# A change to a kernel

A Trainium2 kernel in raw Bass for eight cores. Each change is traced through the code before it is run; then its result is given, and at the end why.

## The inputs

From the reference program:

~~~python
kernel_name = 'mk_decoder_preln_d1_seqx_r8_8889a7'
~~~

The reference program's inputs, by name, type and shape, before any split over the cores:

~~~text
x: float32 [8, 256, 256]
ctx_2048: float32 [8, 1601, 256]
L0_attn_Wq: float32 [256, 2048]
L0_attn_Wk: float32 [256, 512]
L0_attn_Wv: float32 [256, 512]
L0_attn_Wo: float32 [2048, 256]
L0_xattn_q_w: float32 [256, 256]
L0_xattn_q_b: float32 [256]
L0_xattn_k_w: float32 [256, 256]
L0_xattn_k_b: float32 [256]
L0_xattn_v_w: float32 [256, 256]
L0_xattn_v_b: float32 [256]
L0_xattn_k_img_w: float32 [256, 256]
L0_xattn_k_img_b: float32 [256]
L0_xattn_v_img_w: float32 [256, 256]
L0_xattn_v_img_b: float32 [256]
L0_xattn_o_w: float32 [256, 256]
L0_xattn_o_b: float32 [256]
L0_xattn_norm_q_w: float32 [256]
L0_xattn_norm_k_w: float32 [256]
L0_xattn_norm_k_img_w: float32 [256]
L0_ffn_Wr: float32 [256, 8]
L0_ffn_Wg: float32 [8, 256, 256]
L0_ffn_Wu: float32 [8, 256, 256]
L0_ffn_Wd: float32 [8, 256, 256]
~~~

## The kernel

This version passes the check below. Parts that the changes do not touch are left out, as marked.

~~~python
import concourse.bass as bass
from concourse import mybir
from contextlib import ExitStack
F32 = mybir.dt.float32
BF16 = mybir.dt.bfloat16
F32R = mybir.dt.float32r
I32 = mybir.dt.int32
ALU = mybir.AluOpType
ACT = mybir.ActivationFunctionType
X_AXIS = mybir.AxisListType.X
P = 128
CORES, S, D = 8, 256, 256
NT = S // P
FT = D // P
LN_EPS, RMS_EPS = 1e-5, 1e-6
HQ, HKV, HD, WIN = 16, 4, 128, 64
NBLK = S // WIN
NSTEP = NBLK * 2
P_RING = 4
NH, XD = 16, 16
N_TXT, N_IMG = 1344, 257
NKEY = N_TXT + N_IMG
KT_TILES = -(-NKEY // P)
LAST = NKEY - (KT_TILES - 1) * P
MIX = N_TXT // P
HALF = N_TXT - MIX * P
NG = 4
GH = NH // NG
PHASES = [(g, qt) for qt in range(NT) for g in range(NG)]
NPH = len(PHASES)
NPAIR = NPH // 2
PSTEPS = -(-KT_TILES // 2)
XSTEP = NPH * PSTEPS
PARTS = [(0, 0), (1, 0), (2, 0), (0, 1), (1, 1), (0, 2), (1, 2)]
QSLOT = [(0, 3), (3, 5), (5, 7)]
NPART = len(PARTS)
KROWS = XD * NPART
XROWS = KROWS + 2
TOPROW = XD * (NPART - 1)
MAXN = N_TXT // 3
MAX_CHUNKS = [(0, MAXN), (MAXN, MAXN), (2 * MAXN, MAXN), (N_TXT, N_IMG)]
NCHK = len(MAX_CHUNKS)
NO_SCORE = -3e38
XP_RING = 3
KW_RING = 3
CHUNKS = [(0, 2), (2, 4), (4, 6), (6, 8), (8, 10), (10, 11), (11, 13)]
NCH = len(CHUNKS)
NORM_BATCHES = [(0, 6), (6, 13)]
VW = XD + 1
E, F = 8, 256
W_OWN = 4
W_RAW = 2
NEWTON = 3
def kinds_of(t):
    return [(0, 0, P)] if t < MIX else [(0, 0, HALF), (1, HALF, P)] if t == MIX else [(1, 0, key_count(t))]
def chunk_of(t):
    return next((j, t - t0) for j, (t0, t1) in enumerate(CHUNKS) if t0 <= t < t1)
def v_slots(t):
    return (t,) if t < MIX else (MIX, MIX + 1) if t == MIX else (t + 1,)
def key_count(t):
    return LAST if t == KT_TILES - 1 else P
def chunk_keys(j):
    return CHUNKS[j][0] * P, min(CHUNKS[j][1] * P, NKEY)
def key_kinds(j):
    k0, k1 = chunk_keys(j)
    return [(w, max(k0, a), min(k1, b)) for w, a, b in ((0, 0, N_TXT), (1, N_TXT, NKEY)) if max(k0, a) < min(k1, b)]
EARLY = 3
def maxima(ph):
    return [("mx", ph, h, c) for h in range(GH) for c in range(NCHK)]
def step_tiles(s):
    i = s % PSTEPS
    return range(2 * i, min(2 * i + 2, KT_TILES))
FRONT = [(("ak", 0), 0), (("ak", 1), 1), (("aq", 0), 1), (("aq", 1), 1), (("ak", 2), 1), (("ak", 3), 2), (("vt", 0), 1), (("vt", 1), 0),
         (("aq", 2), 1), (("aq", 3), 2), (("aq", 4), 1), (("kind",), 0), (("aq", 5), 1), (("aq", 6), 0), (("aq", 7), 0)]
class Context:
    def __init__(self):
        self.made, self.squared = 0, 0
        self.after = [(6, g) for g in ([("kr", 0)], [], [("sc", 0)], [("kt", 0), ("sc", 1), ("ks", 0)],
                                       [("kp", 0), ("kt", 1), ("sc", 2), ("ks", 1)], [("kp", 1), ("kt", 2), ("ks", 2)])]
        self.after += [(13, g) for g in ([("kr", 1), ("kp", 2)], [], [("sc", 3)], [("kt", 3), ("sc", 4)],
                                         [("ks", 3), ("kt", 4), ("sc", 5)], [("ks", 4), ("kt", 5), ("kp", 3), ("sc", 6)],
                                         [("ks", 5), ("kt", 6), ("kp", 4)], [("ks", 6), ("kp", 5)],
                                         [("kp", 6), ("krow",)] + [("kd", g) for g in range(NG)])]
    def product(self):
        t = self.made
        self.made += 1
        j, i = chunk_of(t)
        last = t + 1 == CHUNKS[j][1]
        return [("kv", t)] + self.squares(t) + ([("ct", j + 2)] if last and j + 2 < NCH else [])
    def squares(self, until):
        out = [("sq", t) for t in range(self.squared, until)]
        self.squared = until
        return out
    def next(self):
        if not self.after or self.after[0][0] > self.made:
            return []
        need, group = self.after.pop(0)
        return (self.squares(need) if self.squared < need else []) + group
def schedule():
    context = Context()
    ev = [("ln",), ("ct", 0)] + context.product() + [("xt",), ("ct", 1)]
    for e, keys in FRONT:
        for _ in range(keys):
            ev += context.product()
        ev += [e] + context.next()
    early = maxima(0)
    def some(n):
        return [early.pop(0) for _ in range(min(n, len(early)))]
    behind = {3: [("o", 0, 0), ("o", 0, 1)], 4: [("o", 0, 2), ("o", 0, 3), ("x1", 0)], 5: [("xa", 0), ("xT", 0)], 6: [("q", 0), ("qsq", 0)],
              7: [("qr", 0)]}
    for i in range(-2, NSTEP):
        ev += [("n", i)] if i >= 0 else []
        ev += [("s", i + 2)] if i + 2 < NSTEP else []
        ev += [("v", i - 1)] if i == 4 else []
        ev += [("e", i + 1)] if 0 <= i + 1 < NSTEP else []
        ev += [("t", i)] if i >= 0 else []
        ev += [("v", i - 1)] if i >= 1 and i != 4 else []
        ev += context.next() + behind.get(i, [])
    while context.after:
        ev += context.next()
    ev += [("v", NSTEP - 1), ("o", 1, 0), ("qx", 0, 0)] + some(4) + [("o", 1, 1)] + some(4) + [("qx", 0, 1), ("o", 1, 2)] + some(len(early))
    ev += [("mred", 0), ("o", 1, 3), ("mpost", 0)] + maxima(1)[:EARLY] + [("x1", 1), ("wd", 0), ("wd", 1), ("wrd",)]
    mid = {s: [] for s in range(XSTEP)}
    end = {s: [] for s in range(XSTEP + 1)}
    for ph in range(1, NPH):
        s0, s1 = max(0, PSTEPS * (ph - 1) - 2), PSTEPS * ph - 2
        units = maxima(ph)[EARLY if ph == 1 else 0:]
        for i, e in enumerate(units):
            at, part = divmod(i * (s1 - s0) * 3 // len(units), 3)
            (mid if part == 0 else end)[s0 + at].append(e)
        end[s1 - 1] += [("mred", ph)]
        end[s1] += [("mpost", ph)]
    for at, steps in ((1, [("qx", 0, 2)]), (2, [("xa", 1)]), (3, [("xT", 1), ("xb", 0)]), (4, [("q", 1), ("qsq", 1)]), (6, [("qx", 0, 3), ("xb", 1)]),
                      (8, [("qr", 1)])):
        end[at] += steps
    for g in range(NG):
        end[11 + 2 * g] += [("qx", 1, g)]
    for o in range(NPAIR - 1):
        mid[2 * PSTEPS * (o + 1) + 2] += [("otr", o)]
    for at, steps in ((31, [("atr", 0)]), (32, [("oproj", 0), ("ln3", 0)]), (36, [("ln3a", 0)]), (37, [("cT", 0)])):
        end[at] += steps
    for e, at in ((0, 9), (1, 18), (2, 26), (3, 34), (4, 43), (5, 48)):
        end[at] += [("ws", e), ("wd", e + W_RAW)]
    end[48] += [("wr",)]
    for s in range(XSTEP):
        ev += [("st", s)] + mid[s]
        if s:
            ev += [("pv", s - 1)]
        if s and s % (2 * PSTEPS) == 0:
            ev += [("oev", s // (2 * PSTEPS) - 1)]
        ev += end[s]
    ev += [("pv", XSTEP - 1), ("oev", NPAIR - 1), ("warm", 0, 3), ("otr", NPAIR - 1), ("warm", 0, 6), ("atr", 1), ("warm", 0, 2),
           ("oproj", 1), ("warm", 0, 18), ("ln3", 1), ("cT", 1), ("warm", 0, 3)]
    ev += [("gu", 0), ("router",), ("hi", 0), ("gates",)]
    for e in range(1, E - 1):
        ev += [("gu", e)] + ([("dn", e - 1)] if e < E - 2 else []) + [("hi", e)] + ([("ws", e + W_OWN + 1)] if e <= 2 else [])
    ev += [("gu", E - 1), ("dn", E - 3), ("hi", E - 1), ("dn", E - 2)] + [("dl", t) for t in range(NT)]
    return ev
SCHEDULE = schedule()
MISC1 = dict.fromkeys(("ct", "kv", "kt", "xT", "q", "qx", "mx"), (6, 7))
MISC3 = dict.fromkeys(("mx", "mpost", "xT", "q", "qx", "otr", "atr", "oproj", "cT"), (4, 5, 7))
BANKS = [MISC1 | dict.fromkeys(("xt", "ak", "aq", "vt", "v"), (4, 5)) | {"s": (0, 1), "t": (2, 3)},
         MISC1 | {"v": (4,), "o": (5,), "s": (0, 1), "t": (2, 3), "mx": (0, 1, 2, 3)},
         MISC3 | {"st": (0, 2), "gu": (0, 2), "router": (7,), "dn": (4, 5), "dl": (5, 0)}]
O_BANK = 6
def bank_uses():
    used, turn, place, stretch, before = [0] * 8, {}, {}, 0, None
# ... lines 168 to 172 left out
        banks = BANKS[stretch].get(e[0])
        if banks and e not in place:
# ... lines 175 to 180 left out
PLACE, USED_BEFORE = bank_uses()
def decoder_layer(nc, a, out):
    ctx = ExitStack()
    with ctx:
        def sb(name, shape, dt=F32, stack=ctx):
            return stack.enter_context(nc.sbuf_tensor(name, shape, dt))
        def sem(name):
            return ctx.enter_context(nc.semaphore(name))
        X = sb("X", [P, NT, D])
# ... lines 190 to 202 left out
        Vc = sb("Vc", [P, KT_TILES + 1, NH, VW])
        with ExitStack() as sk:
            ks01_made = sb("ks01_made", [P, 4 * NKEY], stack=sk)
            ks23_wq = sb("ks23_wq", [P, 4 * NKEY], stack=sk)
        w3p = []
        for i in range(2):
            w3p += [sb(f"w3p{W_OWN + 2 * i + k}", [P, 2, 3, FT, F], F32R) for k in range(2)]
            sb(f"w3p_rest{i}", [P, 4 * NKEY - 4 * 3 * FT * F])
        KS = [m[:, :].bitcast(BF16).rearrange("p (g h n) -> p g h n", g=2, h=4) for m in (ks01_made, ks23_wq)]
        QS = sb("QS", [P, NG, 4, S], BF16)
        xq_w = sb("xq_w", [P, FT, D])
        xq_b = sb("xq_b", [P, D])
        norm_q = sb("norm_q", [P, D])
        xn = sb("xn", [P, NT, D])
        qraw = sb("qraw", [P, NT, D])
        qres = xn
        qparts = sb("qparts", [P, NT, NH, XROWS], BF16)
        qpart = qparts[:, :, :, 0:KROWS].rearrange("p u h (i d) -> p u h i d", d=XD)
        sumsq_q = sb("sumsq_q", [P, NT])
        q_rstd = sb("q_rstd", [P, NT])
        xmax = sb("xmax", [P, NPH, GH, 2, NCHK - 1])
        junk = sb("junk", [P, D])
        with ExitStack() as sa:
            XT = sb("XT", [P, FT, S], stack=sa)
            xT = XT
            made = ks01_made
            at = [k * FT * 2 * D for k in range(6)]
# ... lines 230 to 233 left out
            XN = made[:, at[5]:at[5] + NT * D].rearrange("p (t n) -> p t n", t=NT)
# ... lines 235 to 239 left out
            VT = wv_vt[:, FT * HKV * HD:].rearrange("p (h n) -> p h n", h=HKV)
            kw = wv_vt[:, 0:KW_RING * FT * 2 * P].rearrange("p (r f n) -> p r f n", r=KW_RING, f=FT)
            wo = sb("wo", [P, HQ, D], stack=sa)
            QT = sb("QT", [P, NBLK, HQ, WIN], stack=sa)
            KT = sb("KT", [P, HKV, S], stack=sa)
            V = sb("V", [P, 3, HKV * HD], stack=sa)
            PA = sb("PA", [P, P_RING, 512], stack=sa)
            PT = sb("PT", [P, 2, 512], stack=sa)
            OT = sb("OT", [P, HQ, S], stack=sa)
# ... lines 249 to 259 left out
        with ExitStack() as sc:
# ... lines 261 to 266 left out
            PX = sb("PX", [P, XP_RING, 2, 512], stack=sc)
            Osb = sb("Osb", [P, 2, S], stack=sc)
            attn = sb("attn", [P, NT, D], stack=sc)
            oinv = sb("oinv", [P, 2, 2, 4], stack=sc)
            otmp = sb("otmp", [P, 2, 64], stack=sc)
            wr = sb("wr", [P, FT, E], stack=sc)
# ... lines 273 to 284 left out
        psum = ctx.enter_context(nc.psum_tensor("psum", [P, 8, 512], F32))
# ... lines 286 to 308 left out
        qsq_done, q_parts, q_copied = sem("qsq_done"), sem("q_parts"), sem("q_copied")
        mneg_ready = sem("mneg_ready")
        pv_done, o_evac, o_scaled = sem("pv_done"), sem("o_evac"), sem("o_scaled")
# ... lines 312 to 319 left out
        def wait_full(eng, *e):
            b, n = PLACE[e]
            eng.wait_ge(bank_full[b], n + 1)
        def wait_read(eng, *e):
            b, n = PLACE[e]
            eng.wait_ge(bank_free[b], n + 1)
        def wait_all_read(eng, steps):
            last = {}
            for e in steps:
                b, n = PLACE[e]
                last[b] = max(last.get(b, 0), n + 1)
            for b, n in sorted(last.items()):
                eng.wait_ge(bank_free[b], n)
        def link_on(eng, semaphore):
            count = [0]
            def link(ins):
                count[0] += 1
                ins.then_inc(semaphore, 1)
                eng.wait_ge(semaphore, count[0])
            return link
        @block.sync
        def _(sp):
            def load_heads(w, n, h0, h1, done):
                sp.dma_start(w[:, :, h0 * HD:h1 * HD],
                             a[n][:, h0 * HD:h1 * HD].rearrange("(f p) n -> p f n", p=P)).then_inc(done, 16)
            def wt(name):
                return a[name].rearrange("(f p) n -> p f n", p=P)
            c_ = a["ctx"]
            def load_text(t0, t1, done):
                sp.dma_start(ctxk[:, t0:t1, :], c_[N_IMG + t0 * P:N_IMG + t1 * P, :].rearrange("(t p) d -> p t d", p=P)).then_inc(done, 16)
            def load_kv(i, s):
                sp.dma_start(xkv_w[i][:, :, 0:D], wt(f"wT_k{s}")).then_inc(load_xkv[i], 16)
                sp.dma_start(xkv_w[i][:, :, D:2 * D], wt(f"wT_v{s}")).then_inc(load_xkv[i], 16)
            def load_kv_bias(i, s):
                sp.dma_start(xkv_b[i][:, 0:D], a[f"L0_xattn_k{s}_b"].partition_broadcast(P)).then_inc(load_kvb[i], 16)
                sp.dma_start(xkv_b[i][:, D:2 * D], a[f"L0_xattn_v{s}_b"].partition_broadcast(P)).then_inc(load_kvb[i], 16)
# ... lines 356 to 386 left out
            for e in SCHEDULE:
                kind_, arg = e[0], e[1:]
                if kind_ == "krow":
                    sp.wait_ge(kind_cast, 1)
                    wait_all_read(sp, [("kv", t) for t in range(KT_TILES)])
                    wait_all_read(sp, [("ak", k) for k in range(2)])
                    sp.wait_ge(k_split, NCH)
                    for half in range(2):
                        sp.dma_start(KS[half][KROWS:XROWS, :, :, :].rearrange("p g h n -> p (g h) n"),
                                     kind.unsqueeze(1).to_broadcast([2, NH // 2, NKEY])).then_inc(kind_rows, 16)
                elif kind_ == "kd":
                    g = arg[0]
                    half, r = divmod(g, 2)
                    for i, (pk, _) in enumerate(PARTS):
                        sp.dma_start(KS[half][XD * i:XD * (i + 1), r, :, :], kp[64 * r:64 * r + 64, pk, half, :]).then_inc(ks_loaded[g], 16)
                elif kind_ == "wrd":
                    sp.dma_start(wr[:, :, :], a["L0_ffn_Wr"].rearrange("(f p) n -> p f n", p=P)).then_inc(load_r, 16)
                    sp.dma_start(tri[:, :, :], a["c_tri"]).then_inc(load_r, 16)
                elif kind_ == "wd":
# ... lines 406 to 418 left out
        @block.tensor
        def _(pe):
            def product(dst, stationary, moving, first, last):
                for k, (s_, m_) in enumerate(((0, 0), (0, 1), (1, 0))):
                    mm = pe.matmul(dst, stationary(s_), moving(m_), start=first and k == 0, stop=last and k == 2)
                return mm
            def project(dst, w, head):
                for f in range(FT):
                    mm = pe.matmul(dst, w[:, f, head * HD:(head + 1) * HD], XT[:, f, :], start=(f == 0), stop=(f == FT - 1))
                return mm
            pe.wait_ge(load_ident, 16)
            OBv = bank[O_BANK].rearrange("p (k q) -> p k q", k=2)
            for e in SCHEDULE:
# ... lines 432 to 438 left out
                if kind_ == "warm":
                    b, n = arg
                    wait_read(pe, "st", XSTEP - 2)
                    for k in range(n):
                        pe.matmul(bank[b], identb[:, :], identb[:, :].unsqueeze(1).to_broadcast([P, 4, P]), start=True, stop=True)
# ... lines 444 to 449 left out
                elif kind_ == "ak":
                    k = arg[0]
                    if k == 0:
                        wait_read(pe, "xt")
                    pe.wait_ge(load_k if k < 2 else load_v, 16)
                    for u in range(2):
                        mm = project(dst[:, u * S:(u + 1) * S], wk if k < 2 else wv, 2 * (k % 2) + u)
# ... lines 457 to 514 left out
                elif kind_ == "ct":
                    j = arg[0]
                    pe.wait_ge(ctx_loaded[(0, 1, 2, 2, 2, 3, 3)[j]], 64 if j >= 5 else 16)
                    for f in range(FT):
                        for i, t in enumerate(range(*CHUNKS[j])):
# ... lines 520 to 550 left out
                elif kind_ == "q":
                    u = arg[0]
                    pe.wait_ge(load_xq, 48)
                    wait_read(pe, "xT", u)
                    for f in range(FT):
                        mm = pe.matmul(dst[:, 0:D], xT[:, f, u * P:(u + 1) * P], xq_w[:, f, :], start=(f == 0), stop=(f == FT - 1))
                    mm.then_inc(done, 1)
                elif kind_ == "qx":
                    u, g = arg
                    pe.wait_ge(q_copied, 3 * (u + 1))
                    for h in range(4):
                        mm = pe.matmul(dst[0:KROWS, h * P:(h + 1) * P], qparts[:, u, GH * g + h, 0:KROWS], identb[:, :], start=True, stop=True)
                    mm.then_inc(done, 1)
                elif kind_ == "mx":
                    ph, h, c = arg
                    g, qt = PHASES[ph]
                    if (h, c) == (0, 0):
                        pe.wait_ge(ks_loaded[g], 16 * NPART)
                        wait_read(pe, "qx", qt, g)
                    k0, kn = MAX_CHUNKS[c]
                    pe.matmul(dst[:, 0:kn], QS[0:KROWS, g, h, qt * P:(qt + 1) * P], KS[g // 2][0:KROWS, g % 2, h, k0:k0 + kn],
                              start=True, stop=True).then_inc(done, 1)
                elif kind_ == "mpost":
                    g, qt = PHASES[arg[0]]
                    pe.wait_ge(mneg_ready, arg[0] + 1)
                    for h in range(GH):
                        mm = pe.matmul(dst[TOPROW:XROWS, h * P:(h + 1) * P], qparts[:, qt, GH * g + h, TOPROW:XROWS], identb[:, :],
                                       start=True, stop=True, tile_position=(0, TOPROW))
                    mm.then_inc(done, 1)
                elif kind_ == "st":
                    s = arg[0]
                    g, qt = PHASES[s // PSTEPS]
                    if s < 2:
                        pe.wait_ge(bank_free[b + 1], USED_BEFORE[b + 1])
                    if s == 0:
                        pe.wait_ge(kind_rows, 32)
                    if s % PSTEPS == 0:
                        wait_read(pe, "mpost", s // PSTEPS)
                    for k, t in enumerate(step_tiles(s)):
                        kn = key_count(t)
                        for h in range(GH):
                            mm = pe.matmul(psum[0:kn, b + k, h * P:(h + 1) * P], KS[g // 2][0:XROWS, g % 2, h, t * P:t * P + kn],
                                           QS[0:XROWS, g, h, qt * P:(qt + 1) * P], start=True, stop=True)
                    mm.then_inc(done, 1)
                elif kind_ == "pv":
                    s = arg[0]
                    ph = s // PSTEPS
                    g = PHASES[ph][0]
                    if s == 0:
                        pe.wait_ge(bank_free[O_BANK], USED_BEFORE[O_BANK])
                        wait_all_read(pe, [("kv", k) for k in range(KT_TILES)])
                    if s and s % (2 * PSTEPS) == 0:
                        pe.wait_ge(o_evac, ph // 2)
                    wait_read(pe, "st", s)
                    for k, t in enumerate(step_tiles(s)):
                        kn = key_count(t)
                        for v in v_slots(t):
                            for h in range(GH):
                                mm = pe.matmul(OBv[32 * h:32 * h + VW, v // (MIX + 1), (g % 2) * P:(g % 2 + 1) * P], Vc[0:kn, v, GH * g + h, :],
                                               PX[0:kn, s % XP_RING, k, h * P:(h + 1) * P], start=(v == 0), stop=(v == KT_TILES),
                                               skip_group_check=True, tile_position=(0, 32 * h))
                    mm.then_inc(pv_done, 1)
                elif kind_ == "otr":
                    pe.wait_ge(o_evac, arg[0] + 1)
                    for kd in range(2):
                        for gg in range(2):
                            o = (2 * kd + gg) * P
                            mm = pe.transpose(dst[:, o:o + P], Osb[:, kd, gg * P:(gg + 1) * P], ident[:, :])
                    mm.then_inc(done, 1)
                elif kind_ == "atr":
                    u = arg[0]
                    wait_all_read(pe, [("otr", 2 * u), ("otr", 2 * u + 1)])
                    for f in range(FT):
                        mm = pe.transpose(dst[:, f * P:(f + 1) * P], attn[:, u, f * P:(f + 1) * P], ident[:, :])
                    mm.then_inc(done, 1)
                elif kind_ == "oproj":
                    u = arg[0]
                    pe.wait_ge(load_xo, 32)
                    wait_read(pe, "atr", u)
                    for f in range(FT):
                        mm = pe.matmul(dst[:, 0:D], attnT[:, f, u * P:(u + 1) * P], xo_w[:, f, :], start=(f == 0), stop=(f == FT - 1))
# ... lines 632 to 645 left out
                elif kind_ == "gu":
                    ex = arg[0]
                    if ex == 0:
                        wait_all_read(pe, [("cT", u) for u in range(NT)])
                    pe.wait_ge(w_lo, ex + 1)
                    for j in range(2):
# ... lines 652 to 672 left out
        def _(act):
# ... lines 674 to 676 left out
            for e in SCHEDULE:
# ... lines 678 to 705 left out
                elif kind_ == "t":
                    i = arg[0]
                    wait_full(act, *e)
                    if i >= 2:
                        wait_full(act, "v", i - 2)
                    act.activation(PT[:, i % 2, :], src, ACT.Copy).then_inc(done, 1)
                elif kind_ == "ct":
                    k0, k1 = chunk_keys(arg[0])
                    wait_full(act, *e)
                    act.activation(ctxT[:, arg[0] % 2, :, 0:k1 - k0], src_f[:, :, 0:k1 - k0], ACT.Copy).then_inc(done, 1)
                elif kind_ == "sq":
                    t = arg[0]
                    kn = key_count(t)
                    wait_read(act, "kv", t)
                    if t:
                        act.wait_ge(sq_done, t)
                    act.activation(junk[0:kn, :], ctxk[0:kn, t, :], ACT.Square, accum_out=sumsq[0:kn, t:t + 1]).then_inc(sq_done, 1)
                elif kind_ == "kt":
                    j = arg[0]
# ... lines 725 to 733 left out
                elif kind_ == "kp":
                    j = arg[0]
                    k0, k1 = chunk_keys(j)
                    wait_read(act, "kt", j)
                    act.activation(kp[:, 1, :, k0:k1], kw[:, j % KW_RING, :, 0:k1 - k0], ACT.Copy).then_inc(k_second, 1)
                elif kind_ == "xT":
                    u = arg[0]
                    wait_full(act, *e)
                    act.activation(xT[:, :, u * P:(u + 1) * P], src[:, 0:D].rearrange("p (f n) -> p f n", f=FT), ACT.Copy).then_inc(done, 1)
                elif kind_ == "qsq":
                    u = arg[0]
                    wait_read(act, "q", u)
                    if u == 0:
                        act.wait_ge(sq_done, KT_TILES)
                    else:
                        act.wait_ge(qsq_done, u)
                    act.activation(junk[:, :], qraw[:, u, :], ACT.Square, accum_out=sumsq_q[:, u:u + 1]).then_inc(qsq_done, 1)
                elif kind_ == "qr":
                    u = arg[0]
                    for i, (s0, s1) in enumerate(QSLOT):
                        act.wait_ge(q_parts, 3 * u + i + 1)
                        act.activation(qpart[:, u, :, s0 + 1:s1, :],
                                       qpart[:, u, :, s0:s0 + 1, :].to_broadcast([P, NH, s1 - s0 - 1, XD]), ACT.Copy).then_inc(q_copied, 1)
                elif kind_ == "qx":
                    u, g = arg
                    wait_full(act, *e)
                    act.activation(QS[0:KROWS, g, :, u * P:(u + 1) * P], src[0:KROWS, :].rearrange("p (h n) -> p h n", h=4),
                                   ACT.Copy).then_inc(done, 1)
                elif kind_ == "mpost":
                    g, qt = PHASES[arg[0]]
                    wait_full(act, *e)
                    act.activation(QS[TOPROW:XROWS, g, :, qt * P:(qt + 1) * P], src[TOPROW:XROWS, :].rearrange("p (h n) -> p h n", h=GH),
                                   ACT.Copy).then_inc(done, 1)
                elif kind_ == "st":
                    s = arg[0]
                    nt, kn = len(step_tiles(s)), key_count(step_tiles(s)[-1])
                    wait_full(act, *e)
                    if s >= XP_RING:
                        act.wait_ge(pv_done, s - XP_RING + 1)
                    act.activation(PX[0:kn, s % XP_RING, 0:nt, :], psum[0:kn, b:b + nt, :], ACT.Exp, scale=float(XD) ** -0.5).then_inc(done, 1)
                elif kind_ == "oev":
                    o = arg[0]
                    act.wait_ge(pv_done, 2 * PSTEPS * (o + 1))
                    if o:
                        wait_full(act, "otr", o - 1)
                    act.activation(Osb[:, :, :], bank[O_BANK].rearrange("p (k q) -> p k q", k=2), ACT.Copy).then_inc(o_evac, 1)
                elif kind_ == "atr":
                    wait_full(act, *e)
                    act.activation(attnT[:, :, arg[0] * P:(arg[0] + 1) * P], src[:, 0:D].rearrange("p (f n) -> p f n", f=FT), ACT.Copy).then_inc(done, 1)
                elif kind_ == "wr":
                    act.wait_ge(load_r, 32)
                    act.activation(wrp[:, 0, :, :], wr[:, :, :], ACT.Copy).then_inc(wr_split, 1)
                elif kind_ == "ws" and arg[0] >= W_OWN + 2:
                    ex = arg[0]
                    act.wait_ge(load_w[ex % W_RAW], 48 * (ex // W_RAW + 1))
                    wait_full(act, "st", XSTEP - 1)
                    act.activation(w3p[ex][:, 0, :, :, :], w3[:, ex % W_RAW, :, :, :], ACT.Copy).then_inc(w_late, 1)
                elif kind_ == "cT":
                    wait_full(act, *e)
                    act.activation(XT3[:, 0, :, arg[0] * P:(arg[0] + 1) * P], src[:, 0:D].rearrange("p (f n) -> p f n", f=FT), ACT.Copy).then_inc(c_xhi, 1)
                elif kind_ == "router":
                    act.wait_ge(c_shift, 1)
# ... lines 796 to 800 left out
                elif kind_ == "hi":
                    ex = arg[0]
                    wait_read(act, "gu", ex)
                    if ex >= 2:
                        wait_full(act, "dn", ex - 2)
                    act.activation(hT[:, ex % 2, 0, :, :], hf[:, ex % 2, :].rearrange("p (m n) -> p m n", m=FT), ACT.Copy).then_inc(c_hhi, 1)
        @block.vector
        def _(dve):
            link = link_on(dve, chain)
            def inverse_root(src, scale, eps, n, result):
# ... lines 811 to 815 left out
                for k in range(NEWTON):
# ... lines 817 to 824 left out
                    link(dve.scalar_tensor_tensor(out=result if k == NEWTON - 1 else y, in0=t, scalar=1.5, in1=y,
                                                  op0=ALU.add, op1=ALU.mult))
            def layer_norm(tiles, dst):
                t0, t1 = tiles[0], tiles[-1] + 1
                for t in tiles:
                    ins = dve.bn_stats(stats[:, t, :], X[:, t, :])
                link(ins)
                for t in tiles:
                    ins = dve.bn_aggr(meanvar[:, t, :], stats[:, t, :])
                link(ins)
                inverse_root(meanvar[:, t0:t1, 1], 1.0, LN_EPS, len(tiles), rstd[:, t0:t1])
                for t in tiles:
                    ins = dve.tensor_scalar(dst[:, t, :], X[:, t, :], meanvar[:, t, 0:1], rstd[:, t:t + 1], ALU.subtract, ALU.mult)
                return ins
# ... lines 839 to 841 left out
            for e in SCHEDULE:
# ... lines 843 to 925 left out
                elif kind_ == "q":
                    u = arg[0]
                    wait_full(dve, *e)
                    dve.tensor_tensor(qraw[:, u, :], src[:, 0:D], xq_b[:, :], ALU.add).then_inc(done, 1)
                elif kind_ == "qr":
                    u = arg[0]
# ... lines 932 to 937 left out
                    link(dve.scalar_tensor_tensor(out=qraw[:, u, :], in0=qraw[:, u, :], scalar=q_rstd[:, u:u + 1], in1=norm_q[:, :],
                                                  op0=ALU.mult, op1=ALU.mult))
                    dve.tensor_copy(part[0], raw).then_inc(q_parts, 1)
                    dve.wait_ge(q_parts, 3 * u + 1)
                    link(dve.tensor_tensor(res, raw, part[0], ALU.subtract))
                    dve.tensor_copy(part[1], res).then_inc(q_parts, 1)
                    dve.wait_ge(q_parts, 3 * u + 2)
                    dve.tensor_tensor(part[2], res, part[1], ALU.subtract).then_inc(q_parts, 1)
                elif kind_ == "mx":
                    ph, h, c = arg
                    w, i = divmod(c, NCHK - 1)
                    wait_full(dve, *e)
                    dve.tensor_reduce(xmax[:, ph, h, w, i:i + 1], src[:, 0:MAX_CHUNKS[c][1]], X_AXIS, ALU.max).then_inc(done, 1)
                elif kind_ == "mred":
                    ph = arg[0]
                    g, qt = PHASES[ph]
                    wait_all_read(dve, maxima(ph))
                    dve.tensor_reduce(qparts[:, qt, GH * g:GH * (g + 1), KROWS:XROWS], xmax[:, ph, :, :, :], X_AXIS, ALU.max,
                                      negate=True).then_inc(mneg_ready, 1)
                elif kind_ == "otr":
                    qt, half = divmod(arg[0], 2)
                    wait_full(dve, *e)
                    ov = src.rearrange("p (k g h d) -> p k g h d", k=2, g=2, h=4)
                    link(dve.reciprocal(oinv[:, :, :, :], ov[:, :, :, :, XD]))
                    scaled = [otmp.rearrange("p g (h d) -> p g h d", h=4), ov[:, 1, :, :, 0:XD]]
                    for kd in range(2):
                        ins = dve.tensor_tensor(scaled[kd], ov[:, kd, :, :, 0:XD], oinv[:, kd, :, :].unsqueeze(3).to_broadcast([P, 2, 4, XD]), ALU.mult)
                    ins.then_inc(o_scaled, 1)
                    dve.wait_ge(o_scaled, arg[0] + 1)
                    dve.tensor_tensor(attn[:, qt, P * half:P * (half + 1)].rearrange("p (g h d) -> p g h d", g=2, h=4), scaled[1], scaled[0],
                                      ALU.add).then_inc(done, 1)
                elif kind_ == "oproj":
                    u = arg[0]
                    wait_full(dve, *e)
                    dve.wait_ge(x_biased, u + 1)
                    dve.tensor_tensor(X[:, u, :], X[:, u, :], src[:, 0:D], ALU.add).then_inc(done, 1)
                elif kind_ == "ln3":
                    u = arg[0]
                    wait_read(dve, "oproj", u)
                    if u:
                        layer_norm([u], XN3).then_inc(c_xn, 1)
# ... lines 979 to 990 left out
                elif kind_ == "router":
                    wait_full(dve, *e)
                    lv = src[:, 0:NT * E].rearrange("p (t e) -> p t e", e=E)
                    link(dve.tensor_reduce(top[:, :], lv, X_AXIS, ALU.max))
                    dve.tensor_tensor(logit[:, :, :], lv, top[:, :].unsqueeze(2).to_broadcast([P, NT, E]), ALU.subtract).then_inc(c_shift, 1)
                elif kind_ == "gates":
                    dve.wait_ge(c_exp, 1)
# ... lines 998 to 1037 left out
        def _(pool):
            link = link_on(pool, pool_chain)
            def inverse_root(src, scale, eps, y):
                n = y.shape[1]
                v, t = (k[:, 0:n] for k in pool_newton)
                link(pool.tensor_scalar(v, src, scale, eps, ALU.mult, ALU.add))
                link(pool.tensor_tensor(y, v, minus_half[:, 0:n], ALU.pow))
                link(pool.tensor_tensor(t, y, y, ALU.mult))
                link(pool.tensor_tensor(t, t, v, ALU.mult))
                link(pool.tensor_scalar(t, t, -0.5, 1.5, ALU.mult, ALU.add))
                return pool.tensor_tensor(y, y, t, ALU.mult)
            link(pool.memset(minus_half[:, :], -0.5))
            pool.memset(Vc[:, :, :, :], 1.0).then_inc(v_init, 1)
            pool.wait_ge(v_init, 1)
            pool.memset(Vc[HALF:P, MIX, :, :], 0.0).then_inc(v_init, 1)
            pool.wait_ge(v_init, 2)
            pool.memset(Vc[0:HALF, MIX + 1, :, :], 0.0).then_inc(v_init, 1)
            pool.wait_ge(load_ident, 16)
            pool.wait_ge(load_mask, 16)
# ... lines 1057 to 1060 left out
            for e in SCHEDULE:
# ... lines 1062 to 1079 left out
                elif kind_ == "xb":
                    u = arg[0]
                    pool.wait_ge(b_xn, u + 1)
                    pool.wait_ge(load_xo, 32)
                    pool.tensor_tensor(X[:, u, :], X[:, u, :], xo_b[:, :], ALU.add).then_inc(x_biased, 1)
                elif kind_ == "ln3" and arg[0] == 0:
                    pool.wait_ge(c_stats, 1)
                    inverse_root(meanvar[:, 0, 1:2], 1.0, LN_EPS, rstd[:, 0:1]).then_inc(c_root, 1)
                elif kind_ == "wr":
                    pool.wait_ge(wr_split, 1)
                    pool.tensor_tensor(wrp[:, 1, :, :], wr[:, :, :], wrp[:, 0, :, :].bitcast(F32), ALU.subtract).then_inc(wr_split, 1)
                elif kind_ == "ws":
                    ex = arg[0]
                    if ex < W_OWN + 2:
                        pool.wait_ge(load_w[ex % W_RAW], 48 * (ex // W_RAW + 1))
                        if ex >= W_OWN:
                            wait_full(pool, "st", XSTEP - 2 * PSTEPS - 1)
                        pool.tensor_copy(w3p[ex][:, 0, :, :, :], w3[:, ex % W_RAW, :, :, :]).then_inc(w_hi, 1)
                        pool.wait_ge(w_hi, ex + 1)
                    else:
                        pool.wait_ge(w_late, ex - W_OWN - 1)
                    for j in range(3):
                        for f in (range(FT) if ex >= W_OWN + 2 else [slice(0, FT)]):
# ... lines 1103 to 1105 left out
def kernel(**inputs):
# ... lines 1107 to 1109 left out
    def constants():
        r = _np.arange(P)[:, None] % WIN
        k = _np.arange(P)[None, :]
        own = (k < WIN) & (k <= r)
        std = (k >= r + 1) & (k <= r + WIN)
        swap = ((k < WIN) & (k <= r)) | ((k >= WIN) & (k - WIN >= r + 1))
        mask = _np.stack([_np.where(m, 0.0, -1e30) for m in (own, std, swap)], 1).astype(_np.float32)
        tri = _np.broadcast_to(_np.tril(_np.ones((E, E), _np.float32), -1), (P, E, E))
        kinds = _np.zeros((2, NKEY), _np.float32)
        kinds[0, :N_TXT] = 1.0
        kinds[1, N_TXT:] = 1.0
        return {"c_ident": _np.eye(P, dtype=_np.float32), "c_mask": mask, "c_tri": _np.ascontiguousarray(tri), "c_kind": kinds}
# ... lines 1122 to 1135 left out
    aps = {n[3:]: nc.dram_tensor(n, v.shape, mybir.dt.from_np(v.dtype), kind="ExternalInput").ap() for n, v in in_maps[0].items()}
    out = nc.dram_tensor("out_x", (S, D), F32, kind="ExternalOutput").ap()
# ... lines 1138 to 1141 left out
~~~

## The check

Each version is built for the chip and then run in the instruction-level simulator with its race detector on. The run must end, and the outputs must be finite and agree with the reference within bounds. A version can fail by a data race, a semaphore race, a deadlock, NaN or inf, wrong values, a read of memory that it has not written, or a refusal by the build. The simulator fills memory that was never written with NaN and refuses most reads of bytes that still belong to an earlier tile. The race detector takes semaphore waits and drains, with what follows from them, as order. Queue order serves between TensorE's matmuls and transposes, except in the row-tile case below; on another engine it does not order a compute instruction's write after an earlier compute instruction's read, whatever the distance. It also counts as data races, when nothing orders them, two engines on one PSUM bank and 32-partition quadrant, reads included; two matmuls from different row tiles of one tiling mode into one bank and quadrant; and two Pool instructions in which different Q7 cores both read or both write the same 16 partitions, the cores being counted from each operand's start partition. A wait on an engine's compute instruction covers its earlier compute instructions. Most reads of SBUF or PSUM bytes last written under another tensor's name are refused, padding included.

## Change 1, to the kernel above

~~~diff
--- before.py
+++ after.py
@@ -26,11 +26,15 @@
 HALF = N_TXT - MIX * P
 NG = 4
 GH = NH // NG
-PHASES = [(g, qt) for qt in range(NT) for g in range(NG)]
-NPH = len(PHASES)
-NPAIR = NPH // 2
-PSTEPS = -(-KT_TILES // 2)
-XSTEP = NPH * PSTEPS
+STAGES = [(0, (0,)), (1, (0,)), (2, (0, 1)), (3, (0, 1)), (0, (1,)), (1, (1,))]
+SUMS = [(0, 1), (2,), (3,), (4, 5)]
+NSUM = len(SUMS)
+TOPS = [(g, qt) for g, qts in STAGES for qt in qts]
+STEPS = [(i, range(t, min(t + (2 if len(qts) == 1 else 1), KT_TILES)))
+         for i, (g, qts) in enumerate(STAGES) for t in range(0, KT_TILES, 2 if len(qts) == 1 else 1)]
+XSTEP = len(STEPS)
+FIRST = [next(s for s, (i, _) in enumerate(STEPS) if i == k) for k in range(len(STAGES))]
+FIRST_SUM = [FIRST[stages[0]] for stages in SUMS] + [XSTEP]
 PARTS = [(0, 0), (1, 0), (2, 0), (0, 1), (1, 1), (0, 2), (1, 2)]
 QSLOT = [(0, 3), (3, 5), (5, 7)]
 NPART = len(PARTS)
@@ -67,9 +71,6 @@
 EARLY = 3
 def maxima(ph):
     return [("mx", ph, h, c) for h in range(GH) for c in range(NCHK)]
-def step_tiles(s):
-    i = s % PSTEPS
-    return range(2 * i, min(2 * i + 2, KT_TILES))
 FRONT = [(("ak", 0), 0), (("ak", 1), 1), (("aq", 0), 1), (("aq", 1), 1), (("ak", 2), 1), (("ak", 3), 2), (("vt", 0), 1), (("vt", 1), 0),
          (("aq", 2), 1), (("aq", 3), 2), (("aq", 4), 1), (("kind",), 0), (("aq", 5), 1), (("aq", 6), 0), (("aq", 7), 0)]
 class Context:
@@ -106,8 +107,9 @@
     early = maxima(0)
     def some(n):
         return [early.pop(0) for _ in range(min(n, len(early)))]
+    parts = [("qc", 0, i) for i in range(len(QSLOT))]
     behind = {3: [("o", 0, 0), ("o", 0, 1)], 4: [("o", 0, 2), ("o", 0, 3), ("x1", 0)], 5: [("xa", 0), ("xT", 0)], 6: [("q", 0), ("qsq", 0)],
-              7: [("qr", 0)]}
+              7: [("qr", 0)] + parts}
     for i in range(-2, NSTEP):
         ev += [("n", i)] if i >= 0 else []
         ev += [("s", i + 2)] if i + 2 < NSTEP else []
@@ -119,37 +121,35 @@
     while context.after:
         ev += context.next()
     ev += [("v", NSTEP - 1), ("o", 1, 0), ("qx", 0, 0)] + some(4) + [("o", 1, 1)] + some(4) + [("qx", 0, 1), ("o", 1, 2)] + some(len(early))
-    ev += [("mred", 0), ("o", 1, 3), ("mpost", 0)] + maxima(1)[:EARLY] + [("x1", 1), ("wd", 0), ("wd", 1), ("wrd",)]
+    ev += [("mred", 0), ("o", 1, 3), ("mpost", 0), ("x1", 1)] + maxima(1)[:EARLY] + [("wd", 0), ("wd", 1), ("wrd",)]
     mid = {s: [] for s in range(XSTEP)}
     end = {s: [] for s in range(XSTEP + 1)}
-    for ph in range(1, NPH):
-        s0, s1 = max(0, PSTEPS * (ph - 1) - 2), PSTEPS * ph - 2
-        units = maxima(ph)[EARLY if ph == 1 else 0:]
+    for tops, s0, s1 in (((1, 2, 3), 0, FIRST[2] - 1), ((4, 5), FIRST[2] - 1, FIRST[3] - 2), ((6, 7), FIRST[3] - 2, FIRST[5] - 2)):
+        units = [e for m in tops for e in maxima(m) + [("mred", m)]][EARLY if 1 in tops else 0:]
         for i, e in enumerate(units):
             at, part = divmod(i * (s1 - s0) * 3 // len(units), 3)
             (mid if part == 0 else end)[s0 + at].append(e)
-        end[s1 - 1] += [("mred", ph)]
-        end[s1] += [("mpost", ph)]
-    for at, steps in ((1, [("qx", 0, 2)]), (2, [("xa", 1)]), (3, [("xT", 1), ("xb", 0)]), (4, [("q", 1), ("qsq", 1)]), (6, [("qx", 0, 3), ("xb", 1)]),
-                      (8, [("qr", 1)])):
+            if e[0] == "mred":
+                end[s0 + at + 1] += [("mpost", e[1])]
+    for at, steps in ((0, [("qx", 0, 2)]), (1, [("xa", 1)]), (2, [("xT", 1), ("xb", 0)]), (3, [("q", 1)]), (4, [("qsq", 1), ("xb", 1)]), (6, [("qr", 1)]),
+                      (7, [("qc", 1, i) for i in range(len(QSLOT))]), (8, [("qx", 1, 2)]), (10, [("qx", 0, 3)]), (14, [("qx", 1, 3)]),
+                      (20, [("qx", 1, 0)]), (22, [("qx", 1, 1)])):
+        end[at][:0] = steps
+    for o in range(NSUM - 1):
+        mid[FIRST_SUM[o + 1] + 2] += [("otr", o)]
+    for at, steps in ((43, [("atr", 0)]), (44, [("oproj", 0), ("ln3", 0)]), (48, [("ln3a", 0)]), (50, [("cT", 0)])):
         end[at] += steps
-    for g in range(NG):
-        end[11 + 2 * g] += [("qx", 1, g)]
-    for o in range(NPAIR - 1):
-        mid[2 * PSTEPS * (o + 1) + 2] += [("otr", o)]
-    for at, steps in ((31, [("atr", 0)]), (32, [("oproj", 0), ("ln3", 0)]), (36, [("ln3a", 0)]), (37, [("cT", 0)])):
-        end[at] += steps
-    for e, at in ((0, 9), (1, 18), (2, 26), (3, 34), (4, 43), (5, 48)):
+    for e, at in ((0, 14), (1, 19), (2, 24), (3, 29), (4, 40), (5, 49)):
         end[at] += [("ws", e), ("wd", e + W_RAW)]
-    end[48] += [("wr",)]
+    end[33] += [("wr",)]
     for s in range(XSTEP):
         ev += [("st", s)] + mid[s]
         if s:
             ev += [("pv", s - 1)]
-        if s and s % (2 * PSTEPS) == 0:
-            ev += [("oev", s // (2 * PSTEPS) - 1)]
+        if s in FIRST_SUM[1:]:
+            ev += [("oev", FIRST_SUM.index(s) - 1)]
         ev += end[s]
-    ev += [("pv", XSTEP - 1), ("oev", NPAIR - 1), ("warm", 0, 3), ("otr", NPAIR - 1), ("warm", 0, 6), ("atr", 1), ("warm", 0, 2),
+    ev += [("pv", XSTEP - 1), ("oev", NSUM - 1), ("warm", 0, 3), ("otr", NSUM - 1), ("warm", 0, 6), ("atr", 1), ("warm", 0, 2),
            ("oproj", 1), ("warm", 0, 18), ("ln3", 1), ("cT", 1), ("warm", 0, 3)]
     ev += [("gu", 0), ("router",), ("hi", 0), ("gates",)]
     for e in range(1, E - 1):
@@ -206,7 +206,7 @@
             ks23_wq = sb("ks23_wq", [P, 4 * NKEY], stack=sk)
         w3p = []
         for i in range(2):
-            w3p += [sb(f"w3p{W_OWN + 2 * i + k}", [P, 2, 3, FT, F], F32R) for k in range(2)]
+            w3p = [sb(f"w3p{W_OWN + 2 - 2 * i + k}", [P, 2, 3, FT, F], F32R) for k in range(2)] + w3p
             sb(f"w3p_rest{i}", [P, 4 * NKEY - 4 * 3 * FT * F])
         KS = [m[:, :].bitcast(BF16).rearrange("p (g h n) -> p g h n", g=2, h=4) for m in (ks01_made, ks23_wq)]
         QS = sb("QS", [P, NG, 4, S], BF16)
@@ -220,7 +220,7 @@
         qpart = qparts[:, :, :, 0:KROWS].rearrange("p u h (i d) -> p u h i d", d=XD)
         sumsq_q = sb("sumsq_q", [P, NT])
         q_rstd = sb("q_rstd", [P, NT])
-        xmax = sb("xmax", [P, NPH, GH, 2, NCHK - 1])
+        xmax = sb("xmax", [P, len(TOPS), GH, 2, NCHK - 1])
         junk = sb("junk", [P, D])
         with ExitStack() as sa:
             XT = sb("XT", [P, FT, S], stack=sa)
@@ -422,6 +422,9 @@
                 for k, (s_, m_) in enumerate(((0, 0), (0, 1), (1, 0))):
                     mm = pe.matmul(dst, stationary(s_), moving(m_), start=first and k == 0, stop=last and k == 2)
                 return mm
+            def step_columns(banks, nq, tile, head):
+                b, c = (tile, head) if nq == 1 else divmod(head, 2)
+                return banks[:, b, c * nq * P:(c + 1) * nq * P]
             def project(dst, w, head):
                 for f in range(FT):
                     mm = pe.matmul(dst, w[:, f, head * HD:(head + 1) * HD], XT[:, f, :], start=(f == 0), stop=(f == FT - 1))
@@ -563,7 +566,7 @@
                     mm.then_inc(done, 1)
                 elif kind_ == "mx":
                     ph, h, c = arg
-                    g, qt = PHASES[ph]
+                    g, qt = TOPS[ph]
                     if (h, c) == (0, 0):
                         pe.wait_ge(ks_loaded[g], 16 * NPART)
                         wait_read(pe, "qx", qt, g)
@@ -571,7 +574,7 @@
                     pe.matmul(dst[:, 0:kn], QS[0:KROWS, g, h, qt * P:(qt + 1) * P], KS[g // 2][0:KROWS, g % 2, h, k0:k0 + kn],
                               start=True, stop=True).then_inc(done, 1)
                 elif kind_ == "mpost":
-                    g, qt = PHASES[arg[0]]
+                    g, qt = TOPS[arg[0]]
                     pe.wait_ge(mneg_ready, arg[0] + 1)
                     for h in range(GH):
                         mm = pe.matmul(dst[TOPROW:XROWS, h * P:(h + 1) * P], qparts[:, qt, GH * g + h, TOPROW:XROWS], identb[:, :],
@@ -579,35 +582,37 @@
                     mm.then_inc(done, 1)
                 elif kind_ == "st":
                     s = arg[0]
-                    g, qt = PHASES[s // PSTEPS]
+                    i, tiles = STEPS[s]
+                    g, qts = STAGES[i]
                     if s < 2:
                         pe.wait_ge(bank_free[b + 1], USED_BEFORE[b + 1])
                     if s == 0:
                         pe.wait_ge(kind_rows, 32)
-                    if s % PSTEPS == 0:
-                        wait_read(pe, "mpost", s // PSTEPS)
-                    for k, t in enumerate(step_tiles(s)):
+                    if s in FIRST:
+                        wait_all_read(pe, [("mpost", TOPS.index((g, qt))) for qt in qts])
+                    for k, t in enumerate(tiles):
                         kn = key_count(t)
                         for h in range(GH):
-                            mm = pe.matmul(psum[0:kn, b + k, h * P:(h + 1) * P], KS[g // 2][0:XROWS, g % 2, h, t * P:t * P + kn],
-                                           QS[0:XROWS, g, h, qt * P:(qt + 1) * P], start=True, stop=True)
+                            mm = pe.matmul(step_columns(psum[0:kn, b:b + 2, :], len(qts), k, h), KS[g // 2][0:XROWS, g % 2, h, t * P:t * P + kn],
+                                           QS[0:XROWS, g, h, qts[0] * P:(qts[-1] + 1) * P], start=True, stop=True)
                     mm.then_inc(done, 1)
                 elif kind_ == "pv":
                     s = arg[0]
-                    ph = s // PSTEPS
-                    g = PHASES[ph][0]
+                    i, tiles = STEPS[s]
+                    g, qts = STAGES[i]
                     if s == 0:
                         pe.wait_ge(bank_free[O_BANK], USED_BEFORE[O_BANK])
                         wait_all_read(pe, [("kv", k) for k in range(KT_TILES)])
-                    if s and s % (2 * PSTEPS) == 0:
-                        pe.wait_ge(o_evac, ph // 2)
+                    if s and s in FIRST_SUM:
+                        pe.wait_ge(o_evac, FIRST_SUM.index(s))
                     wait_read(pe, "st", s)
-                    for k, t in enumerate(step_tiles(s)):
+                    q0 = g % 2 * P if len(qts) == 1 else 0
+                    for k, t in enumerate(tiles):
                         kn = key_count(t)
                         for v in v_slots(t):
                             for h in range(GH):
-                                mm = pe.matmul(OBv[32 * h:32 * h + VW, v // (MIX + 1), (g % 2) * P:(g % 2 + 1) * P], Vc[0:kn, v, GH * g + h, :],
-                                               PX[0:kn, s % XP_RING, k, h * P:(h + 1) * P], start=(v == 0), stop=(v == KT_TILES),
+                                mm = pe.matmul(OBv[32 * h:32 * h + VW, v // (MIX + 1), q0:q0 + len(qts) * P], Vc[0:kn, v, GH * g + h, :],
+                                               step_columns(PX[0:kn, s % XP_RING, :, :], len(qts), k, h), start=(v == 0), stop=(v == KT_TILES),
                                                skip_group_check=True, tile_position=(0, 32 * h))
                     mm.then_inc(pv_done, 1)
                 elif kind_ == "otr":
@@ -619,7 +624,7 @@
                     mm.then_inc(done, 1)
                 elif kind_ == "atr":
                     u = arg[0]
-                    wait_all_read(pe, [("otr", 2 * u), ("otr", 2 * u + 1)])
+                    wait_all_read(pe, [("otr", o) for o in range(NSUM) if any(u in STAGES[i][1] for i in SUMS[o])])
                     for f in range(FT):
                         mm = pe.transpose(dst[:, f * P:(f + 1) * P], attn[:, u, f * P:(f + 1) * P], ident[:, :])
                     mm.then_inc(done, 1)
@@ -748,32 +753,33 @@
                     else:
                         act.wait_ge(qsq_done, u)
                     act.activation(junk[:, :], qraw[:, u, :], ACT.Square, accum_out=sumsq_q[:, u:u + 1]).then_inc(qsq_done, 1)
-                elif kind_ == "qr":
-                    u = arg[0]
-                    for i, (s0, s1) in enumerate(QSLOT):
-                        act.wait_ge(q_parts, 3 * u + i + 1)
-                        act.activation(qpart[:, u, :, s0 + 1:s1, :],
-                                       qpart[:, u, :, s0:s0 + 1, :].to_broadcast([P, NH, s1 - s0 - 1, XD]), ACT.Copy).then_inc(q_copied, 1)
+                elif kind_ == "qc":
+                    u, i = arg
+                    s0, s1 = QSLOT[i]
+                    act.wait_ge(q_parts, 3 * u + i + 1)
+                    act.activation(qpart[:, u, :, s0 + 1:s1, :],
+                                   qpart[:, u, :, s0:s0 + 1, :].to_broadcast([P, NH, s1 - s0 - 1, XD]), ACT.Copy).then_inc(q_copied, 1)
                 elif kind_ == "qx":
                     u, g = arg
                     wait_full(act, *e)
                     act.activation(QS[0:KROWS, g, :, u * P:(u + 1) * P], src[0:KROWS, :].rearrange("p (h n) -> p h n", h=4),
                                    ACT.Copy).then_inc(done, 1)
                 elif kind_ == "mpost":
-                    g, qt = PHASES[arg[0]]
+                    g, qt = TOPS[arg[0]]
                     wait_full(act, *e)
                     act.activation(QS[TOPROW:XROWS, g, :, qt * P:(qt + 1) * P], src[TOPROW:XROWS, :].rearrange("p (h n) -> p h n", h=GH),
                                    ACT.Copy).then_inc(done, 1)
                 elif kind_ == "st":
                     s = arg[0]
-                    nt, kn = len(step_tiles(s)), key_count(step_tiles(s)[-1])
+                    i, tiles = STEPS[s]
+                    nt, kn = max(len(tiles), len(STAGES[i][1])), key_count(tiles[-1])
                     wait_full(act, *e)
                     if s >= XP_RING:
                         act.wait_ge(pv_done, s - XP_RING + 1)
                     act.activation(PX[0:kn, s % XP_RING, 0:nt, :], psum[0:kn, b:b + nt, :], ACT.Exp, scale=float(XD) ** -0.5).then_inc(done, 1)
                 elif kind_ == "oev":
                     o = arg[0]
-                    act.wait_ge(pv_done, 2 * PSTEPS * (o + 1))
+                    act.wait_ge(pv_done, FIRST_SUM[o + 1])
                     if o:
                         wait_full(act, "otr", o - 1)
                     act.activation(Osb[:, :, :], bank[O_BANK].rearrange("p (k q) -> p k q", k=2), ACT.Copy).then_inc(o_evac, 1)
@@ -950,12 +956,12 @@
                     dve.tensor_reduce(xmax[:, ph, h, w, i:i + 1], src[:, 0:MAX_CHUNKS[c][1]], X_AXIS, ALU.max).then_inc(done, 1)
                 elif kind_ == "mred":
                     ph = arg[0]
-                    g, qt = PHASES[ph]
+                    g, qt = TOPS[ph]
                     wait_all_read(dve, maxima(ph))
                     dve.tensor_reduce(qparts[:, qt, GH * g:GH * (g + 1), KROWS:XROWS], xmax[:, ph, :, :, :], X_AXIS, ALU.max,
                                       negate=True).then_inc(mneg_ready, 1)
                 elif kind_ == "otr":
-                    qt, half = divmod(arg[0], 2)
+                    g, qts = STAGES[SUMS[arg[0]][0]]
                     wait_full(dve, *e)
                     ov = src.rearrange("p (k g h d) -> p k g h d", k=2, g=2, h=4)
                     link(dve.reciprocal(oinv[:, :, :, :], ov[:, :, :, :, XD]))
@@ -964,8 +970,11 @@
                         ins = dve.tensor_tensor(scaled[kd], ov[:, kd, :, :, 0:XD], oinv[:, kd, :, :].unsqueeze(3).to_broadcast([P, 2, 4, XD]), ALU.mult)
                     ins.then_inc(o_scaled, 1)
                     dve.wait_ge(o_scaled, arg[0] + 1)
-                    dve.tensor_tensor(attn[:, qt, P * half:P * (half + 1)].rearrange("p (g h d) -> p g h d", g=2, h=4), scaled[1], scaled[0],
-                                      ALU.add).then_inc(done, 1)
+                    if len(qts) == 1:
+                        heads = attn[:, qts[0], 0:P].rearrange("p (g h d) -> p g h d", g=2, h=4)
+                    else:
+                        heads = attn[:, :, GH * XD * g:GH * XD * (g + 1)].rearrange("p u (h d) -> p u h d", h=4)
+                    dve.tensor_tensor(heads, scaled[1], scaled[0], ALU.add).then_inc(done, 1)
                 elif kind_ == "oproj":
                     u = arg[0]
                     wait_full(dve, *e)
@@ -1093,7 +1102,7 @@
                     if ex < W_OWN + 2:
                         pool.wait_ge(load_w[ex % W_RAW], 48 * (ex // W_RAW + 1))
                         if ex >= W_OWN:
-                            wait_full(pool, "st", XSTEP - 2 * PSTEPS - 1)
+                            wait_full(pool, "st", FIRST_SUM[NSUM - 1] - 1)
                         pool.tensor_copy(w3p[ex][:, 0, :, :, :], w3[:, ex % W_RAW, :, :, :]).then_inc(w_hi, 1)
                         pool.wait_ge(w_hi, ex + 1)
                     else:
~~~

### Trace

1. The diff, in its order.
 - Constants: `STAGES`, `SUMS`, `TOPS`, `STEPS`, `FIRST`, `FIRST_SUM` replace `PHASES`, `NPH`, `NPAIR`, `PSTEPS`; `step_tiles` goes.
 - `schedule`: new event `qc`, `x1` of tile 1 moved ahead of three maxima, new placements of mx, mred, mpost, qx, otr, atr, ws, wr.
 - `w3p`: experts 6, 7 now lie over `ks01_made`, experts 4, 5 over `ks23_wq`.
 - `xmax`: first free size `len(TOPS)`.
 - PE: `step_columns`; mx, mpost, st, pv, atr reindexed.
 - ACT: qr becomes qc; st and oev counts.
 - DVE: mred, otr destination. Pool: the wait before `w3p[4]`.

2. Numbers. `KT_TILES`=13, `LAST`=65, `MIX`=10. Steps per stage are 7, 7, 13, 13, 7, 7, so `XSTEP`=54, `FIRST`=[0,7,14,27,40,47], `FIRST_SUM`=[0,14,27,40,54]. `TOPS`=(0,0),(1,0),(2,0),(2,1),(3,0),(3,1),(0,1),(1,1): eight, so `xmax` keeps its shape.

3. Does any maximum come before its query block? Range one has 51-3=48 units over 13 steps. Unit 13 (mred 1) gives 13*39//48=10, `end[3]`, mpost 1 in `end[4]`, before step 7. Top 2 starts at unit 14, `end[3]`; `("qx",0,2)` is in `end[0]`. Top 3 starts at unit 31: 1209//48=25, at 8, part 1, `end[8]`. `("qx",1,2)` is also in `end[8]`, but `end[at][:0] = steps` puts it in front. Mred 3 is unit 47: 38, `end[12]`, mpost `end[13]`, before `st` 14. This closes by one step.

4. Range two: 34 units over 13..25. Top 4 starts at `mid[13]`, qx(0,3) at 10; top 5 at `mid[19]`, qx(1,3) at 14; mpost 4 at `end[19]`, mpost 5 at `end[25]`, `st` 27 needs both. Range three: 25..45. Top 6 at `mid[25]`, qx(1,0) at 20; top 7 at `mid[35]`, qx(1,1) at 22; mpost 6 at `end[35]` for step 40, mpost 7 at `end[45]` for 47. Mred runs 0..7 in order, so `mneg_ready >= arg+1` means the right one.

5. Tile 1 chain: xa 1, xT 2, q 3, qsq 4, qr 6, qc 7, qx 8. Each waits only on an earlier event. Three `qc` increments per tile keep `q_copied, 3 * (u + 1)`; each waits `3*u+i+1`, as before. `xb` 1 at step 4 waits `b_xn` 2, from xa 1. Mpost reads slot 6 of `qparts`, written by ACT; PE already waited on `q_copied` at the qx that precedes it.

6. Score banks. One-tile-of-query stage: `banks[:, tile, head*128...]`, as before. Two-query stage: head 0 to bank b columns 0:256, head 1 to 256:512, heads 2, 3 to b+1. N=256 fp32 stays in one bank. QS columns 0:256 of one head are contiguous. ACT takes `nt = max(len(tiles), len(qts))`: 2 for all steps of stage 2, and 1 for step 6 (one tile, one query block). At step 26, kn=65 and both banks have rows 0:65 written. PX is read by pv through the same column rule, rows 0:kn. No unwritten element is read.

7. Does `st` in bank b+1 overtake a reader? Only `st` uses 1 and 3 here; bank b's free count comes from the ACT read of both banks, or of bank b alone in a one-tile step, where b+1 was last read two `st` steps earlier on the same ACT queue, covered by that wait. Steps 0 and 1 have `USED_BEFORE`. The stretch choice in `bank_uses` is partly left out; the printed bank sets keep 1, 3 and 6 clear of other users during the `st` steps of the last stretch.

8. PX ring: ACT step s waits `pv_done` s-2, so pv s-3 is complete; PE issues that pv right after `st` s-2. No cycle.

9. Accumulation in bank 6. Sum 0: stages 0 and 1 write columns 0:128 and 128:256 of each half. `start=(v == 0)` clears the quadrant's bits in the whole bank, not data, so stage 1's start leaves stage 0's finished sums. v=11 finds its bits clear and overwrites, v=12, 13 add. The PSUM page of the Trainium skill gives that rule. Sum 1: q0=0, N=256, the start clears all and both halves get 256 columns. Correct.

10. Evacuation: oev waits 14, 27, 40, 54 pv; pv 14, 27, 40 wait `o_evac` 1, 2, 3. The schedule puts oev 0 at s=14 after pv 13. oev o waits PE's otr o-1, at `mid[16]`, `mid[29]`, `mid[42]`. Final sum: oev 3, then otr 3. All earlier events.

11. Does otr put heads in place? For sums 0 and 3, `attn[:, qt, 0:128]`, groups 0, 1. For sums 1, 2 the middle axis is the query block: `attn[:, :, 64g:64g+64]` as [P,2,4,16] matches `scaled`. g=2 gives 128:192, g=3 gives 192:256. Every column of both tiles is written once. atr 0 waits sums 0, 1, 2 and sits at 43, after otr 2 at 42; atr 1 waits 1, 2, 3. Sum 3 writes tile 1 only, clear of atr 0's read. Reuse of `otmp` is covered by the linked reciprocal's wait on the DVE.

12. Weight overlay. List building: first pass [6,7], second [4,5]+[6,7], so `w3p[4]` stays expert 4 if the four owned ones are put in front (left out). 2*3072=6144 floats fit in 6404. `w3p[4]` and `w3p[5]` lie over KS 2, 3, whose last reader is step 39; Pool waits `st` `FIRST_SUM[3]-1`=39 full. Mx of tops 4, 5 come earlier on PE, which the TensorE page says completes matmuls in order. DMA writes of those rows were waited by PE (`ks_loaded`, `kind_rows`). Experts 6 and 7 over KS 0, 1: ACT waits `st` 53 full; Pool's part waits `w_late`. Closed. Had the names stayed in the old order, expert 4 would have hit live keys; it does not.

13. Warm: waits `st` 52, even, bank 0; `st` 53 is in bank 2. The even count 54 leaves `gu` 0 on bank 0 as 56 did.

14. `wr` at 33: ACT waits `load_r` 32, Pool waits `wr_split` 1. Where `wrp` lies is left out; the attention scratch of the first part is dead well before 33. `x1` of tile 1 only moves ahead of three DVE reductions; its `o` fills are issued earlier. No removed name survives in the printed lines.

15. Forecast: every traced wait refers to an earlier event, columns and counts agree. The riskiest new access is Pool's write of `w3p[4]` over the group 2 keys, closed by `wait_full(pool, "st", FIRST_SUM[NSUM - 1] - 1)`. What remains is the left-out placement code. A pass is expected.

Verdict before the run: it passes the check (chance of passing: 88 in 100).

### Result

The version passed the check. It also gave the right result on a Trainium2 chip.

## Why change 1 passed

A near version deadlocked:

~~~text
DeadlockException: Deadlock detected!
simulate(): machine quiescent with 21 timeline(s) still parked — deadlock:
  core 0 I-153: parked on SemWait { wait: SyncWait { sync_type: semaphore, id: 179, ant_name: Some("w_lo"), wait_mode: sem_ge_imm, wait_value: Some(5), wait_reg: None }, receive_overhead_ns: 0 }
  core 0 I-2400: parked on SemWait { wait: SyncWait { sync_type: semaphore, id: 107, ant_name: Some("bank_full7"), wait_mode: sem_ge_imm, wait_value: Some(28), wait_reg: None }, receive_overhead_ns: 8 }
[cut]
~~~

From that version to this one:

~~~diff
--- before.py
+++ after.py
@@ -125,5 +125,5 @@
     mid = {s: [] for s in range(XSTEP)}
     end = {s: [] for s in range(XSTEP + 1)}
-    for tops, s0, s1 in (((1, 2, 3), 0, FIRST[2] - 2), ((4, 5), FIRST[2] - 2, FIRST[3] - 2), ((6, 7), FIRST[3] - 2, FIRST[5] - 2)):
+    for tops, s0, s1 in (((1, 2, 3), 0, FIRST[2] - 1), ((4, 5), FIRST[2] - 1, FIRST[3] - 2), ((6, 7), FIRST[3] - 2, FIRST[5] - 2)):
         units = [e for m in tops for e in maxima(m) + [("mred", m)]][EARLY if 1 in tops else 0:]
         for i, e in enumerate(units):
@@ -132,8 +132,8 @@
             if e[0] == "mred":
                 end[s0 + at + 1] += [("mpost", e[1])]
-    for at, steps in ((0, [("qx", 0, 2)]), (1, [("xa", 1), ("xT", 1)]), (2, [("q", 1), ("xb", 0)]), (3, [("qsq", 1), ("xb", 1)]), (5, [("qr", 1)]),
-                      (6, [("qc", 1, 0)]), (7, [("qc", 1, 1), ("qc", 1, 2), ("qx", 1, 2)]), (9, [("qx", 0, 3)]), (12, [("qx", 1, 3)]),
+    for at, steps in ((0, [("qx", 0, 2)]), (1, [("xa", 1)]), (2, [("xT", 1), ("xb", 0)]), (3, [("q", 1)]), (4, [("qsq", 1), ("xb", 1)]), (6, [("qr", 1)]),
+                      (7, [("qc", 1, i) for i in range(len(QSLOT))]), (8, [("qx", 1, 2)]), (10, [("qx", 0, 3)]), (14, [("qx", 1, 3)]),
                       (20, [("qx", 1, 0)]), (22, [("qx", 1, 1)])):
-        end[at] += steps
+        end[at][:0] = steps
     for o in range(NSUM - 1):
         mid[FIRST_SUM[o + 1] + 2] += [("otr", o)]
~~~

The easiest break was in the TensorE queue. The first "mx" of a top executes `wait_read(pe, "qx", qt, g)`, a wait for a read of output that the same engine produces at "qx". If "qx" stands later in `SCHEDULE`, the engine waits for its own later instruction. That rule comes from the code.

`TOPS[3]` is group 2, query block 1, so it needs `("qx", 1, 2)`. Its first maximum is unit 31 of 48. In this version the range has 13 steps: 31*39//48 = 25, at 8, part 1, so it goes to `end[8]`. `("qx", 1, 2)` is put there too, but `end[at][:0] = steps` places it in front.

In the near version the range had 12 steps: 31*36//48 = 23, at 7, part 2, so `end[7]`. There `("qx", 1, 2)` was also in `end[7]`, but `end[at] += steps` put it behind the maximum. TensorE then stops at that maximum for ever.

The message fits: 21 timelines parked, among them waits on `bank_full7` and `w_lo`. The printed part does not name the "mx" wait; those two are likely engines starved behind TensorE. Every other top has its "qx" in front of its first "mx" in both versions.

The trace in hindsight. The forecast was right. Step 3 decided it: it placed top 3's first maximum and `("qx",1,2)` both in `end[8]` and closed the question with `end[at][:0] = steps`, the very line that the near version lacks. Step 15 ranked Pool's write of `w3p[4]` as the riskiest access instead; the near run shows that the order in step 3 was a live risk. Step 7 (stretch choice), step 12 (which experts come first in the list), step 13 (`gu` 0 on bank 0) and step 14 (`wrp`, the waits of `x1`) rested partly on left-out lines; the passing run, in the simulator and on the chip, settles these doubts for this version.

To carry over. When a schedule generator spreads consumers by integer division and inserts producers by hand, compute the slot of each group's first consumer and, where both fall in one slot, check which is in front on an engine that waits for a read of its own later output.
